# A change to a kernel

A Trainium2 kernel in raw Bass. Each change is traced through the code before it is run; then its result is given, and at the end why.

## The inputs

The reference program's inputs, by name, type and shape:

~~~text
L0_attn_resid_pre: float32 [2, 1024, 256]
L0_attn_W_Q: float32 [16, 256, 128]
L0_attn_W_K: float32 [16, 256, 128]
L0_attn_W_V: float32 [16, 256, 128]
L0_attn_W_O: float32 [16, 128, 256]
L0_attn_b_Q: float32 [16, 128]
L0_attn_b_K: float32 [16, 128]
L0_attn_b_V: float32 [16, 128]
L0_attn_b_O: float32 [256]
L0_ffn_lut: float32 [16]
L0_ffn_gate_idx: int32 [688, 256]
L0_ffn_up_idx: int32 [688, 256]
L0_ffn_down_idx: int32 [256, 688]
L1_attn_W_in: float32 [256, 768]
L1_attn_b_in: float32 [768]
L1_attn_W_out: float32 [256, 256]
L1_attn_b_out: float32 [256]
L1_attn_gamma: float32 [256]
L1_attn_beta: float32 [256]
L1_ffn_w_fc: float32 [640, 256]
L1_ffn_w_proj: float32 [256, 640]
~~~

## The kernel

This version passes the check below. Parts that the changes do not touch are left out, as marked.

~~~python
from contextlib import ExitStack
import concourse.bass as bass
from concourse import mybir
F32 = mybir.dt.float32
F32R = mybir.dt.float32r
I32 = mybir.dt.int32
ALU = mybir.AluOpType
ACT = mybir.ActivationFunctionType
AX = mybir.AxisListType
P = 128
B, S, D = 2, 1024, 256
T = B * S // P
KT = D // P
H, DH = 16, 128
CH = 512
# ... lines 16 to 18 left out
IT = 6
# ... lines 20 to 22 left out
HID = 640
HT = HID // P
# ... lines 25 to 38 left out
def wait(eng, sem, value):
    if not isinstance(value, int) or value > 0:
        eng.wait_ge(sem, value)
def split_products(pe, out, parts, **flags):
    n = len(parts)
    for i, (whi, wlo, xhi, xlo) in enumerate(parts):
        pe.matmul(out, whi, xhi, start=(i == 0), stop=False, **flags)
        pe.matmul(out, whi, xlo, start=False, stop=False, **flags)
        last = pe.matmul(out, wlo, xhi, start=False, stop=(i == n - 1), **flags)
    return last
def front_block(nc, x, idx, lut, b_o, ident_d, acc, xt_hi, xt_lo, ident):
    G = 4
    TG = T // G
    WG = KT * INTER
    WCOLS = 2 * WG + IT * D
    with ExitStack() as ctx:
        def sb(name, shape, dt=F32):
            return ctx.enter_context(nc.sbuf_tensor(name, shape, dt))
        def pb(name, shape):
            return ctx.enter_context(nc.psum_tensor(name, shape, F32))
# ... lines 59 to 65 left out
        xn = sb("f_xn", [P, T, D])
# ... lines 67 to 76 left out
        h32 = sb("f_h32", [P, 2, CH])
        ht_hi = sb("f_ht_hi", [P, IT, CH], F32R)
        ht_lo = sb("f_ht_lo", [P, IT, CH], F32R)
# ... lines 80 to 88 left out
        var_done = sem("f_var_done")
        std_done = sem("f_std_done")
        rstd_done = sem("f_rstd_done")
# ... lines 92 to 105 left out
        h_done = sem("f_h_done")
# ... lines 107 to 123 left out
        def _(act):
# ... lines 125 to 136 left out
            def candidates(m):
# ... lines 138 to 144 left out
                for j in range(LUT // 2):
                    act.activation(candidate(m, j, cols), bit[:, m % 2, 0, 0:cols], ACT.Identity,
                                   bias=lut_sb[:, 2 * j:2 * j + 1],
                                   scale=dlut[:, j:j + 1]).then_inc(cand_done, 1)
# ... lines 149 to 189 left out
        def _(dve):
# ... lines 191 to 204 left out
            for g in range(G):
                ts = range(g * TG, (g + 1) * TG)
                dve.wait_ge(x_in[g], 16)
                for t in ts:
                    last = dve.bn_stats(stats[:, t, :], acc[:, t, :])
                last.then_inc(stats_done, 1)
                dve.wait_ge(stats_done, 2 * g + 1)
                for t in ts:
                    last = dve.bn_aggr(mv[:, t, :], stats[:, t, :])
# ... lines 214 to 217 left out
            for g in range(G):
# ... lines 219 to 222 left out
                for t in range(g * TG, (g + 1) * TG):
                    last = dve.tensor_scalar(xn[:, t, :], acc[:, t, :], mv[:, t, 0:1], rstd[:, t:t + 1],
# ... lines 225 to 261 left out
        def _(pe):
            pe.wait_ge(ident_in, 16)
            for n in range(G * KT):
# ... lines 265 to 268 left out
                for t in range(TG):
                    last = pe.transpose(gate[n % 2][:, t * P:(t + 1) * P],
# ... lines 271 to 278 left out
            def down_products(c, i):
                m = ISIZE[i]
                pe.wait_ge(hlo_done, c * IT + i + 1)
                for t in range(TG):
# ... lines 283 to 286 left out
                    last = pe.matmul(o, lo, wd_hi[0:m, i, :], start=False, stop=(i == IT - 1))
# ... lines 288 to 305 left out
def heads_block(nc, w_qkv, w_o, tri_d, cos_d, sin_d, rec_rows, acc, xt_hi, xt_lo, ident):
# ... lines 307 to 321 left out
    with ExitStack() as ctx:
# ... lines 323 to 354 left out
        scores = [ctx.enter_context(nc.psum_tensor(f"a_scores{i}", [P, S], F32)) for i in range(2)]
# ... lines 356 to 380 left out
        tr_done = sem("a_tr_done")
# ... lines 382 to 390 left out
        out_done = sem("a_out_done")
# ... lines 392 to 464 left out
        def _(act):
# ... lines 466 to 477 left out
            def slot(u):
# ... lines 479 to 487 left out
                def exp(w, t):
                    act.wait_ge(nmax_done, w.count(8, t + 1))
                    r = e[:, t % 4, 0:(t + 1) * P]
                    act.activation(r, r, ACT.Exp, bias=nmax[:, w.batch, t:t + 1],
                                   scale=1.0).then_inc(exp_done, 1)
# ... lines 493 to 517 left out
                def z_upper(c):
# ... lines 519 to 522 left out
                    act.activation(z_hi[:, c * CH:(c + 1) * CH], z[:, c, :], ACT.Copy).then_inc(zhi_done, 1)
                for j in range(QT):
# ... lines 525 to 541 left out
                    if u.exists() and u.o % 2 and j == 1:
                        act.wait_ge(raw_o_in, u.head() * 16 + 16)
                        if (v_ + -1).exists():
                            act.wait_ge(out_done, (v_ + -1).count(4, 4))
                        act.activation(wo_hi[:, :], raw_o[:, :], ACT.Copy).then_inc(wohi_done, 1)
# ... lines 547 to 563 left out
        def _(pool):
            def weights_lo(a, b, done):
                pool.wait_ge(whi_done, done)
                pool.tensor_tensor(w_lo[:, a:b, :, :],
                                   raw[:, a * MQKV:b * MQKV].rearrange("p (m k n) -> p m k n", m=b - a, k=KT),
                                   w_hi[:, a:b, :, :].bitcast(F32), ALU.subtract).then_inc(wlo_done, 1)
            def slot(u):
                n, v_ = u + 1, u + -1
                def mask(w, j):
                    pool.wait_ge(sign_done, w.count(8, j + 1))
                    d = g[:, j % 4, j * P:(j + 1) * P]
                    pool.tensor_tensor(d, d, tri[:, :], ALU.mult).then_inc(mask_done, 1)
                def mult(w, t):
                    pool.wait_ge(exp_done, w.count(8, t + 1))
                    a = g[:, t % 4, 0:(t + 1) * P]
                    pool.tensor_tensor(a, a, e[:, t % 4, 0:(t + 1) * P], ALU.mult).then_inc(mult_done, 1)
                def rotation_sum(m):
                    pool.wait_ge(rot_done, n.count(4, m + 1))
                    pool.tensor_tensor(rot_a[:, m % 2, :], rot_a[:, m % 2, :], rot_b[:, m % 2, :],
                                       ALU.add).then_inc(rotsum_done, 1)
                def qk_lower(m):
# ... lines 585 to 587 left out
                    pool.tensor_tensor(qk_lo[:, n.batch, mat, r], rot_a[:, m % 2, :],
                                       qk_hi[:, n.batch, mat, r].bitcast(F32),
                                       ALU.subtract).then_inc(qklo_done, 1)
                for j in range(QT):
# ... lines 592 to 601 left out
                    if u.exists() and u.o % 2 and j == 1:
                        pool.wait_ge(wohi_done, u.head() + 1)
                        pool.tensor_tensor(wo_lo[:, :], raw_o[:, :], wo_hi[:, :].bitcast(F32),
                                           ALU.subtract).then_inc(wolo_done, 1)
# ... lines 606 to 623 left out
        def _(dve):
            def slot(u):
                n, v_ = u + 1, u + -1
                def magnitudes(j):
# ... lines 628 to 631 left out
                    dve.tensor_tensor_reduce(e[:, j % 4, 0:(j + 1) * P], scores[j % 2][:, 0:(j + 1) * P],
                                             g[:, j % 4, 0:(j + 1) * P], SCALE, 0.0, ALU.mult, ALU.max,
                                             top[:, u.batch, j:j + 1]).wait_op(tables_in, 32, "sem-ge").then_inc(max_done, 1)
                    dve.wait_ge(max_done, u.count(8, j + 1))
                    dve.tensor_scalar(nmax[:, u.batch, j:j + 1], top[:, u.batch, j:j + 1], -1.0, None,
                                      ALU.mult).then_inc(nmax_done, 1)
                def rotate(m):
                    mat, c = (KMAT, QMAT)[m % 2], m // 2
                    dve.wait_ge(proj_done, n.count(6, m + 1))
                    dve.wait_ge(whi_done, n.head() * 2 + 2)
                    if m >= 2:
                        dve.wait_ge(qklo_done, n.count(4, m - 1))
                    elif u.exists():
                        dve.wait_ge(qklo_done, u.count(4, m + 3))
                    ps = place(u, "proj", 1, m)
                    r = slice(c * CH, (c + 1) * CH)
                    dve.scalar_tensor_tensor(out=rot_a[:, m % 2, :], in0=ps[:, :], scalar=bias[:, mat:mat + 1],
                                             in1=cos[:, r], op0=ALU.add, op1=ALU.mult)
                    for a, b in ((0, 64), (64, 0)):
                        last = dve.scalar_tensor_tensor(
                            out=rot_b[b:b + 64, m % 2, :], in0=ps[a:a + 64, :],
                            scalar=bias[a:a + 64, mat:mat + 1], in1=sin[a:a + 64, r],
                            op0=ALU.add, op1=ALU.mult)
                    last.then_inc(rot_done, 1)
                def weights_t(d, t):
                    w = u + d
                    half, col = t // 4, t % 4 * P
                    for job in range(TJ[t], TJ[t + 1]):
                        a = 4 * (job - TJ[t])
                        b = min(a + 4, t + 1)
                        dve.wait_ge(tr_done, w.count(12, job + 1))
                        if job == TJ[t] and (w + -1).exists():
                            dve.wait_ge(pv_done, (w + -1).count(2, half + 1))
                        src = place(u, "tr", d, job)[:, 0:(b - a) * P].rearrange("p (k n) -> p k n", n=P)
                        dve.tensor_copy(wt[half][:, a:b, col:col + P], src).then_inc(wt_done, 1)
                def reciprocals(w, c):
                    dve.wait_ge(sum_done, w.count(8, 4 * c + 4))
                    dve.tensor_scalar(den_eps[:, c, :], den[:, w.batch, 4 * c:4 * c + 4], 1e-6, None,
                                      ALU.add).then_inc(dene_done, 1)
# ... lines 671 to 674 left out
                    dve.reciprocal(rec[:, c, :], den_eps[:, c, :]).then_inc(rec_done, 1)
                def normalise(slot_, d, c):
                    w = u + -1
                    dve.wait_ge(pv_done, w.count(2, c + 1))
                    dve.wait_ge(rec_in[c], w.count(16, 16))
                    if (w + -1).exists():
                        dve.wait_ge(zlo_done, (w + -1).count(2, c + 1))
                    dve.tensor_tensor(z[:, c, :], place(slot_, "pv", d, c)[:, :], rec_bc[:, c, :],
                                      ALU.mult).then_inc(z_done, 1)
                def z_lower(c):
                    dve.wait_ge(zhi_done, v_.count(2, c + 1))
                    r = slice(c * CH, (c + 1) * CH)
                    dve.tensor_tensor(z_lo[:, r], z[:, c, :], z_hi[:, r].bitcast(F32),
                                      ALU.subtract).then_inc(zlo_done, 1)
                def add_out(q):
                    dve.wait_ge(out_done, v_.count(4, q + 1))
                    if (v_ + -1).exists():
                        dve.wait_ge(acc_done, (v_ + -1).count(4, q + 1))
                    t = acc[:, v_.batch * QT + 2 * q:v_.batch * QT + 2 * q + 2, :]
                    dve.tensor_tensor(t, t, place(u, "out", -1, q)[:, :].rearrange("p (t n) -> p t n", t=2),
                                      ALU.add).then_inc(acc_done, 1)
                for j in range(QT):
                    if n.exists() and 1 <= j <= 4:
                        rotate(j - 1)
# ... lines 699 to 703 left out
                    if v_.exists():
                        if j == 0:
                            normalise(v_, 0, 0)
# ... lines 707 to 712 left out
                        if j == 4:
                            normalise(u, -1, 1)
# ... lines 715 to 734 left out
        def _(pe):
            def slot(u):
                n, v_ = u + 1, u + -1
                def score(w, j):
# ... lines 739 to 741 left out
                    q = slice(j * P, (j + 1) * P)
                    q_hi, q_lo = qk_hi[:, w.batch, QMAT, q], qk_lo[:, w.batch, QMAT, q]
                    for a in range(0, (j + 1) * P, CH):
                        r = slice(a, min(a + CH, (j + 1) * P))
                        last = split_products(pe, scores[j % 2][:, r],
                                              [(q_hi, q_lo, qk_hi[:, w.batch, KMAT, r],
                                                qk_lo[:, w.batch, KMAT, r])])
                    last.then_inc(scores_done, 1)
                def project(m):
# ... lines 751 to 754 left out
                    r = slice(n.batch * S + c * CH, n.batch * S + (c + 1) * CH)
                    split_products(pe, bank[:, :],
                                   [(w_hi[:, mat, kt, :], w_lo[:, mat, kt, :], xt_hi[:, kt, r], xt_lo[:, kt, r])
                                    for kt in range(KT)]).then_inc(proj_done, 1)
                def transposes(d, t):
                    pe.wait_ge(mult_done, (u + d).count(8, t + 1))
                    for job in range(TJ[t], TJ[t + 1]):
                        a = 4 * (job - TJ[t])
                        bank = take_bank(pe, u, "tr", d, job)
                        for k in range(a, min(a + 4, t + 1)):
                            last = pe.transpose(bank[:, (k - a) * P:(k - a + 1) * P],
                                                g[:, t % 4, k * P:(k + 1) * P], ident[:, :])
                        last.then_inc(tr_done, 1)
                def value_product(d, c, part):
# ... lines 769 to 775 left out
                    for k in range(4 * part, 4 * part + 4):
                        a = max(k - 4 * c, 0) * P
                        last = pe.matmul(bank[:, a:CH], v[:, w.batch, k, :], wt[c][:, k, a:CH],
                                         start=(k == 0), stop=(k == 4 * c + 3))
                    if part == c:
                        last.then_inc(pv_done, 1)
                def values_transpose(c):
                    pe.wait_ge(vt_done, n.count(2, c + 1))
                    bank = take_bank(pe, u, "vtr", 1, c)
                    for k in range(4):
                        last = pe.transpose(bank[:, k * P:(k + 1) * P], vt[:, c, k * P:(k + 1) * P],
                                            ident[:, :])
                    last.then_inc(vtr_done, 1)
                def output(q):
# ... lines 790 to 792 left out
                    for i in range(2):
                        r = slice((2 * q + i) * P, (2 * q + i + 1) * P)
# ... lines 795 to 797 left out
                        last = pe.matmul(o, z_lo[:, r], wo_hi[:, :], start=False, stop=True)
                    last.then_inc(out_done, 1)
# ... lines 800 to 831 left out
def back_block(nc, w_in_d, b_q_d, b_kv_d, w_out_d, b_out_d, gb_d, w_fc_d, w_proj_d, cos_d, sin_d, out,
               acc, xt_hi, xt_lo, ident):
    G = 4
    TG = T // G
    TB = S // P
    R = D // 4
    NW = HID * D
    with ExitStack() as ctx:
        def sb(name, shape, dt=F32):
            return ctx.enter_context(nc.sbuf_tensor(name, shape, dt))
        def pb(name, shape):
            return ctx.enter_context(nc.psum_tensor(name, shape, F32))
        def sem(name):
            return ctx.enter_context(nc.semaphore(name))
        stats = sb("b_stats", [P, 2, T, 6])
        mv = sb("b_mv", [P, 2, T, 2])
        veps = sb("b_veps", [P, 2, T])
        std = sb("b_std", [P, 2, T])
        rstd = sb("b_rstd", [P, 2, T])
        xn = sb("b_xn", [P, T, D])
# ... lines 852 to 854 left out
        w_in = sb("b_w_in", [P, KT * 3 * D])
        w_in_hi = sb("b_w_in_hi", [P, KT, 3 * D], F32R)
        w_in_lo = sb("b_w_in_lo", [P, KT, 3 * D], F32R)
        gb = sb("b_gb", [P, 2 * KT])
        b_q = sb("b_b_q", [P, KT])
        b_kv = sb("b_b_kv", [P, 2 * D])
        b_out = sb("b_b_out", [P, D])
        kv = sb("b_kv", [P, TB, 2 * D])
        rot = sb("b_rot", [P, 2, 2, TB, R])
        cos = sb("b_cos", [P, TB, R])
        sin = sb("b_sin", [P, TB, R])
        squares = sb("b_squares", [P, 2, TB])
        norms = sb("b_norms", [P, 2, TB])
        normp = sb("b_normp", [P, TB])
        inv = sb("b_inv", [P, TB])
        a_col = sb("b_a_col", [P, KT])
        w_out = sb("b_w_out", [P, KT, D])
        w_a = sb("b_w_a", [P, KT, D])
        w_a_hi = sb("b_w_a_hi", [P, KT, D], F32R)
        w_a_lo = sb("b_w_a_lo", [P, KT, D], F32R)
        w_raw = sb("b_w_raw", [P, 2, HT * D])
        w_ter = sb("b_w_ter", [P, 2, HT * D], F32R)
        wsum = sb("b_wsum", [P, 2])
        wmean = sb("b_wmean", [P, 2])
        thr = sb("b_thr", [P, 2])
        nthr = sb("b_nthr", [P, 2])
        ones = sb("b_ones", [P, P])
        r32 = sb("b_r32", [P, 2, CH])
        h32 = sb("b_h32", [P, 2, CH])
        ht_hi = sb("b_ht_hi", [P, HT, CH], F32R)
        ht_lo = sb("b_ht_lo", [P, HT, CH], F32R)
        trb = [pb(f"b_tr{i}", [P, CH]) for i in range(2)]
# ... lines 887 to 892 stand in the diff
        stat = sem("b_stat")
        var_done = sem("b_var_done")
        std_done = sem("b_std_done")
        rstd_done = sem("b_rstd_done")
        norm1 = sem("b_norm1")
        norm2 = sem("b_norm2")
        res_done = sem("b_res_done")
        tr_done = sem("b_tr_done")
        shift_done = sem("b_shift_done")
        thi_done = sem("b_thi_done")
        tlo_done = sem("b_tlo_done")
        wih_done = sem("b_wih_done")
        wil_done = sem("b_wil_done")
        ones_done = sem("b_ones_done")
        wsum_done = sem("b_wsum_done")
        wtot_done = sem("b_wtot_done")
        wmean_done = sem("b_wmean_done")
        tern = sem("b_tern")
        kv_proj = sem("b_kv_proj")
        kv_done = sem("b_kv_done")
        sq_done = sem("b_sq_done")
        norms_done = sem("b_norms_done")
        inv_done = sem("b_inv_done")
        rotk = sem("b_rotk")
        rotv = sem("b_rotv")
        prod_done = sem("b_prod_done")
        a_done = sem("b_a_done")
        acol_done = sem("b_acol_done")
        wa_done = sem("b_wa_done")
        wah_done = sem("b_wah_done")
        wal_done = sem("b_wal_done")
        q_proj = sem("b_q_proj")
        q_done = sem("b_q_done")
        qh_done = sem("b_qh_done")
        ql_done = sem("b_ql_done")
        fc_done = sem("b_fc_done")
        relu_done = sem("b_relu_done")
        h_done = sem("b_h_done")
        hh_done = sem("b_hh_done")
        hl_done = sem("b_hl_done")
        y_done = sem("b_y_done")
        out_done = sem("b_out_done")
# ... lines 935 to 942 stand in the diff
            eng.tensor_tensor(re, re, sin[:, :, :], ALU.mult).then_inc(done, 1)
            eng.wait_ge(done, base + 2)
            eng.tensor_tensor(im, im, cos[:, :, :], ALU.mult).then_inc(done, 1)
            eng.wait_ge(done, base + 4)
            eng.tensor_tensor(im, im, re, ALU.add).then_inc(done, 1)
            eng.wait_ge(done, base + 5)
            eng.tensor_tensor(re, rot[:, m, 0, :, :], rot[:, m, 1, :, :], ALU.subtract).then_inc(done, 1)
        @block.sync
        def _(sp):
            sp.dma_start(w_raw[:, 0, :], w_fc_d).then_inc(w_raw_in, 16)
            sp.dma_start(w_raw[:, 1, :], w_proj_d).then_inc(w_raw_in, 16)
            sp.dma_start(w_in[:, :], w_in_d).then_inc(w_in_in, 16)
            sp.dma_start(gb[:, :], gb_d).then_inc(small_in, 16)
            sp.dma_start(b_q[:, :], b_q_d).then_inc(small_in, 16)
            sp.dma_start(b_kv[:, :], b_kv_d[0, :].partition_broadcast(P)).then_inc(small_in, 16)
            sp.dma_start(b_out[:, :], b_out_d[0, :].partition_broadcast(P)).then_inc(small_in, 16)
            sp.dma_start(cos[:, :, :], cos_d).then_inc(small_in, 16)
            sp.dma_start(sin[:, :, :], sin_d).then_inc(small_in, 16)
            sp.dma_start(w_out[:, :, :], w_out_d).then_inc(small_in, 16)
            for g in range(G):
                sp.wait_ge(out_done, 2 * g + 2)
# ... lines 964 to 1001 stand in the diff
                act.wait_ge(wa_done, 2 * (b + 1))
                if b:
                    act.wait_ge(y_done, 4)
                act.activation(w_a_hi[:, :, :], w_a[:, :, :], ACT.Copy).then_inc(wah_done, 1)
            for g in range(G):
                for t in range(g * TG, (g + 1) * TG):
                    act.wait_ge(kv_done, t + 1)
# ... lines 1009 to 1015 stand in the diff
                    act.wait_ge(q_proj, n + 1)
                    if n >= 2:
                        act.wait_ge(ql_done, n - 1)
                    act.activation(yt[:, half, :], qb[half][:, :], ACT.Identity,
                                   bias=b_q[:, half:half + 1]).then_inc(q_done, 1)
                    act.wait_ge(q_done, n + 1)
                    act.wait_ge(q_proj, KT * (g + 1))
                    act.activation(yt_hi[:, half, g * CH:(g + 1) * CH], yt[:, half, :],
# ... lines 1024 to 1047 stand in the diff
            pool.wait_ge(wih_done, 1)
            pool.tensor_tensor(w_in_lo[:, :, :], w_in[:, :].rearrange("p (k n) -> p k n", k=KT),
                               w_in_hi[:, :, :].bitcast(F32), ALU.subtract).then_inc(wil_done, 1)
            pool.wait_ge(small_in, SMALL)
            for g in range(G):
                t = acc[:, g * TG:(g + 1) * TG, :]
                pool.wait_ge(norm1, g + 1)
                pool.tensor_tensor(t, t, xn[:, g * TG:(g + 1) * TG, :], ALU.add).then_inc(res_done, 1)
                pool.wait_ge(res_done, 2 * g + 1)
                pool.tensor_tensor(t, t, b_out[:, :].unsqueeze(1).to_broadcast([P, TG, D]),
# ... lines 1058 to 1064 stand in the diff
                                   ALU.subtract).then_inc(wal_done, 1)
                for n in range(2 * HT * b, 2 * HT * (b + 1)):
                    pool.wait_ge(hh_done, n + 1)
                    pool.tensor_tensor(ht_lo[:, n % HT, :], h32[:, n % 2, :],
                                       ht_hi[:, n % HT, :].bitcast(F32), ALU.subtract).then_inc(hl_done, 1)
        @block.vector
# ... lines 1071 to 1077 stand in the diff
                dve.wait_ge(stat, base + 1)
                for t in ts:
                    last = dve.bn_aggr(mv[:, which, t, :], stats[:, which, t, :])
                last.then_inc(stat, 1)
                dve.wait_ge(stat, base + 2)
# ... lines 1083 to 1098 stand in the diff
                    dve.tensor_tensor(xt_lo[:, kt, r], trb[n % 2][:, :], xt_hi[:, kt, r].bitcast(F32),
                                      ALU.subtract).then_inc(tlo_done, 1)
                else:
                    dve.tensor_tensor(yt_lo[:, kt, r], yt[:, kt, :], yt_hi[:, kt, r].bitcast(F32),
# ... lines 1103 to 1134 stand in the diff
                                  ALU.add).then_inc(acol_done, 1)
                dve.wait_ge(acol_done, b + 1)
                if b:
                    dve.wait_ge(wal_done, b)
# ... lines 1139 to 1150 stand in the diff
                    dve.wait_ge(qh_done, n + 1)
# ... lines 1152 to 1200 stand in the diff
                            last = pe.transpose(trb[n % 2][:, t * P:(t + 1) * P],
                                                xn[:, g * TG + t, kt * P:(kt + 1) * P], ident[:, :])
                        last.then_inc(tr_done, 1)
            def column_gate(b):
                pe.wait_ge(prod_done, b + 1)
                pe.wait_ge(inv_done, 2 * b + 2)
                if b == 0:
                    pe.wait_ge(wmean_done, 1)
# ... lines 1209 to 1220 stand in the diff
                    r = slice(t * P, (t + 1) * P)
                    split_products(pe, kvb[t % 2][:, :],
                                   [(yt_hi[:, kt, r], yt_lo[:, kt, r], w_in_hi[:, kt, D:3 * D],
                                     w_in_lo[:, kt, D:3 * D]) for kt in range(KT)]).then_inc(kv_proj, 1)
                for half in range(KT):
                    n = KT * g + half
                    if n >= 2:
                        pe.wait_ge(q_done, n - 1)
                    r, c = slice(g * CH, (g + 1) * CH), slice(half * P, (half + 1) * P)
# ... lines 1230 to 1256 stand in the diff
                    for i in range(2):
                        t = 2 * k + i
                        o = kvb[k][:, i * D:(i + 1) * D]
                        r = slice(g * CH + t * P, g * CH + (t + 1) * P)
                        for half in range(KT):
# ... lines 1262 to 1273 stand in the diff
    with ExitStack() as ctx:
        def sb(name, shape, dt=F32):
            return ctx.enter_context(nc.sbuf_tensor(name, shape, dt))
        acc = sb("acc", [P, T, D])
        xt_hi = sb("xt_hi", [P, KT, B * S], F32R)
        xt_lo = sb("xt_lo", [P, KT, B * S], F32R)
        ident = sb("ident", [P, P])
        front_block(nc, x, idx, lut, b_o, ident_d, acc, xt_hi, xt_lo, ident)
        heads_block(nc, w_qkv, w_o, tri_d, cos_t, sin_t, rec_rows, acc, xt_hi, xt_lo, ident)
        back_block(nc, w_in, b_q, b_kv, w_out, b_out, gb, w_fc, w_proj, cos_r, sin_r, out,
                   acc, xt_hi, xt_lo, ident)
def kernel(**inputs):
    import numpy as _np
    import concourse.bacc as _bacc
    from concourse import mybir as _mybir
    from concourse.bass_utils import run_bass_kernel_spmd as _run
    f32 = _np.float32
    a = {k: _np.asarray(v) for k, v in inputs.items()}
    def even_odd(w):
        return _np.concatenate([w[..., 0::2], w[..., 1::2]], -1)
    def even_odd_half(w):
        n = w.shape[-1] // 2
        return _np.concatenate([even_odd(w[..., :n]), w[..., n:]], -1)
    def tiles(w):
        return w.reshape(-1, P, w.shape[-1]).transpose(1, 0, 2).reshape(P, -1)
    w3 = _np.stack([even_odd(a["L0_attn_W_K"]), even_odd(a["L0_attn_W_Q"]), a["L0_attn_W_V"]], 1)
    b3 = _np.stack([even_odd(a["L0_attn_b_K"]), even_odd(a["L0_attn_b_Q"]), a["L0_attn_b_V"]], 2)
    w3 = w3.reshape(H, 3, KT, P, DH).transpose(0, 3, 1, 2, 4).reshape(H, P, 3 * KT * DH)
    w_qkv = _np.pad(_np.concatenate([w3, b3], -1), ((0, 1), (0, 0), (0, 0)))
    down = _np.zeros((IT, P, D), a["L0_ffn_down_idx"].dtype)
    for i in range(IT):
        down[i, :ISIZE[i]] = a["L0_ffn_down_idx"].T[IOFF[i]:IOFF[i] + ISIZE[i]]
    idx = _np.concatenate([tiles(a["L0_ffn_gate_idx"].T), tiles(a["L0_ffn_up_idx"].T),
                           down.transpose(1, 0, 2).reshape(P, -1)], 1)
    w_in = a["L1_attn_W_in"]
    w_in = _np.concatenate([even_odd_half(w_in[:, i * D:(i + 1) * D]) for i in range(3)], 1)
    b_in = _np.concatenate([even_odd_half(a["L1_attn_b_in"][i * D:(i + 1) * D]) for i in range(3)])
    w_out = even_odd_half(a["L1_attn_W_out"].T).T
# ... lines 1312 to 1314 left out
    arrays = {
# ... lines 1316 to 1321 left out
        "w_in": tiles(w_in),
        "b_q": b_in[:D].reshape(KT, P).T,
        "b_kv": b_in[D:].reshape(1, 2 * D),
        "w_out": w_out.reshape(KT, P, D).transpose(1, 0, 2),
        "b_out": a["L1_attn_b_out"].reshape(1, D),
        "gb": _np.concatenate([a["L1_attn_gamma"].reshape(KT, P).T, a["L1_attn_beta"].reshape(KT, P).T], 1),
        "w_fc": tiles(a["L1_ffn_w_fc"].T),
        "w_proj": tiles(a["L1_ffn_w_proj"].T),
        "ident": _np.eye(P, dtype=f32),
        "tri": _np.tril(_np.ones((P, P), f32)),
        "cos_t": _np.concatenate([cos.T, cos.T], 0),
        "sin_t": _np.concatenate([sin.T, -sin.T], 0),
# ... lines 1334 to 1345 left out
~~~

## The check

Each version is built for the chip and then run in the instruction-level simulator with its race detector on. The run must end, and the outputs must be finite and agree with the reference within bounds. A version can fail by a data race, a semaphore race, a deadlock, NaN or inf, wrong values, a read of memory that it has not written, or a refusal by the build. The simulator fills memory that was never written with NaN and refuses most reads of bytes that still belong to an earlier tile.

## Change 1, to the kernel above

~~~diff
--- before.py
+++ after.py
@@ -887,6 +887,7 @@
         kvb = [pb(f"b_kvb{i}", [P, CH]) for i in range(2)]
         qb = [pb(f"b_qb{i}", [P, CH]) for i in range(2)]
         small = pb("b_small", [P, CH])
+        sqb = pb("b_sqb", [P, CH])
         w_in_in = sem("b_w_in_in")
         small_in = sem("b_small_in")
         w_raw_in = sem("b_w_raw_in")
@@ -935,8 +936,11 @@
         stored = sem("b_stored")
         block = ctx.enter_context(nc.Block())
         out_v = out.rearrange("(g t p) d -> g p t d", p=P, t=TG)
-        def rotate(eng, m, done, base):
-            re, im = kv[:, :, m * D:m * D + R], kv[:, :, m * D + R:m * D + 2 * R]
+        kvs = [kv, xn[:, :, :].rearrange("p (t two) d -> p t (two d)", two=2)]
+        def rotate(eng, m, done, b):
+            re, im = (kvs[b][:, :, m * D + i * R:m * D + (i + 1) * R] for i in (0, 1))
+            base = 6 * b
+            wait(eng, done, base)
             eng.tensor_tensor(rot[:, m, 0, :, :], re, cos[:, :, :], ALU.mult).then_inc(done, 1)
             eng.tensor_tensor(rot[:, m, 1, :, :], im, sin[:, :, :], ALU.mult).then_inc(done, 1)
             eng.wait_ge(done, base + 1)
@@ -964,38 +968,41 @@
                 sp.dma_start(out_v[g], acc[:, g * TG:(g + 1) * TG, :]).then_inc(stored, 16)
             sp.wait_ge(stored, 16 * G)
         SMALL = 16 * 7
+        fcb = trb + qb
         @block.scalar
         def _(act):
             def roots(which, g):
-                act.wait_ge(var_done, 2 * g + which + 1)
+                act.wait_ge(var_done, G * which + g + 1)
                 s = slice(g * TG, (g + 1) * TG)
                 act.activation(std[:, which, s], veps[:, which, s], ACT.Sqrt).then_inc(std_done, 1)
             def upper(which, g, kt):
-                n = 4 * g + 2 * which + kt
+                n = KT * (G * which + g) + kt
                 r = slice(g * CH, (g + 1) * CH)
                 act.wait_ge(tr_done, n + 1)
                 if which == 0:
                     act.activation(xt_hi[:, kt, r], trb[n % 2][:, :], ACT.Copy).then_inc(thi_done, 1)
                     return
-                if n >= 4:
-                    act.wait_ge(tlo_done, n - 3)
+                if g:
+                    act.wait_ge(tlo_done, n - KT + 1)
                 act.activation(yt[:, kt, :], trb[n % 2][:, :], ACT.Identity, bias=gb[:, KT + kt:KT + kt + 1],
                                scale=gb[:, kt:kt + 1]).then_inc(shift_done, 1)
                 act.wait_ge(shift_done, KT * g + kt + 1)
                 act.activation(yt_hi[:, kt, r], yt[:, kt, :], ACT.Copy).then_inc(thi_done, 1)
+            for g in range(G):
+                roots(0, g)
+            act.wait_ge(w_in_in, 16)
+            act.activation(w_in_hi[:, :, :], w_in[:, :].rearrange("p (k n) -> p k n", k=KT),
+                           ACT.Copy).then_inc(wih_done, 1)
+            for g in range(G):
+                for kt in range(KT):
+                    upper(0, g, kt)
+                roots(1, g)
             act.wait_ge(w_raw_in, 32)
             for m in range(2):
                 act.activation(ht_hi[:, :, :].rearrange("p a b -> p (a b)")[:, m * HT * D:(m + 1) * HT * D],
                                w_raw[:, m, :], ACT.Abs, accum_out=wsum[:, m:m + 1]).then_inc(wsum_done, 1)
-            act.wait_ge(w_in_in, 16)
-            act.activation(w_in_hi[:, :, :], w_in[:, :].rearrange("p (k n) -> p k n", k=KT),
-                           ACT.Copy).then_inc(wih_done, 1)
             act.wait_ge(small_in, SMALL)
             for g in range(G):
-                roots(0, g)
-                for kt in range(KT):
-                    upper(0, g, kt)
-                roots(1, g)
                 for kt in range(KT):
                     upper(1, g, kt)
             def weights_a_hi(b):
@@ -1009,7 +1016,7 @@
                     for m in range(2):
                         if t or m:
                             act.wait_ge(sq_done, 2 * t + m)
-                        act.activation(small[:, D:2 * D], kv[:, t % TB, m * D:(m + 1) * D], ACT.Square,
+                        act.activation(sqb[:, 0:D], kvs[t // TB][:, t % TB, m * D:(m + 1) * D], ACT.Square,
                                        accum_out=squares[:, m, t % TB:t % TB + 1]).then_inc(sq_done, 1)
                 for half in range(KT):
                     n = KT * g + half
@@ -1024,24 +1031,28 @@
                                    ACT.Copy).then_inc(qh_done, 1)
                 if g % 2:
                     act.wait_ge(sq_done, 2 * (g + 1) * TG)
+                    wait(act, inv_done, g // 2)
                     act.activation(norms[:, :, :], squares[:, :, :], ACT.Sqrt).then_inc(norms_done, 1)
                 if g == 3:
                     weights_a_hi(0)
-            for g in range(G):
-                for i in range(HT):
-                    n = HT * g + i
-                    act.wait_ge(fc_done, n + 1)
-                    act.wait_ge(wmean_done, 1)
-                    if n >= 2:
-                        act.wait_ge(h_done, n - 1)
-                    act.activation(r32[:, n % 2, :], trb[n % 2][:, :], ACT.Relu,
-                                   scale=wmean[:, 0:1]).then_inc(relu_done, 1)
-                    act.wait_ge(h_done, n + 1)
-                    if g:
-                        act.wait_ge(y_done, 2 * g)
-                    act.activation(ht_hi[:, i, :], h32[:, n % 2, :], ACT.Copy).then_inc(hh_done, 1)
-                if g == 1:
+            def relu(n):
+                act.wait_ge(fc_done, n + 1)
+                act.wait_ge(wmean_done, 1)
+                if n >= 2:
+                    act.wait_ge(h_done, n - 1)
+                act.activation(r32[:, n % 2, :], fcb[n % 4][:, :], ACT.Relu,
+                               scale=wmean[:, 0:1]).then_inc(relu_done, 1)
+            def hidden_upper(n):
+                act.wait_ge(h_done, n + 1)
+                wait(act, y_done, 2 * (n // HT))
+                act.activation(ht_hi[:, n % HT, :], h32[:, n % 2, :], ACT.Copy).then_inc(hh_done, 1)
+            relu(0)
+            for n in range(G * HT):
+                if n + 1 < G * HT:
+                    relu(n + 1)
+                if n == 2 * HT:
                     weights_a_hi(1)
+                hidden_upper(n)
         @block.gpsimd
         def _(pool):
             pool.memset(ones[:, :], 1.0).then_inc(ones_done, 1)
@@ -1058,7 +1069,7 @@
                                    ALU.add).then_inc(res_done, 1)
             for b in range(B):
                 pool.wait_ge(sq_done, 2 * TB * (b + 1))
-                rotate(pool, 1, rotv, 6 * b)
+                rotate(pool, 1, rotv, b)
             for b in range(B):
                 pool.wait_ge(wah_done, b + 1)
                 pool.tensor_tensor(w_a_lo[:, :, :], w_a[:, :, :], w_a_hi[:, :, :].bitcast(F32),
@@ -1071,7 +1082,7 @@
         def _(dve):
             def statistics(which, g, src):
                 ts = range(g * TG, (g + 1) * TG)
-                base = 4 * g + 2 * which
+                base = 2 * (G * which + g)
                 for t in ts:
                     last = dve.bn_stats(stats[:, which, t, :], src[:, t, :])
                 last.then_inc(stat, 1)
@@ -1083,16 +1094,17 @@
                 s = slice(g * TG, (g + 1) * TG)
                 dve.tensor_scalar(veps[:, which, s], mv[:, which, s, 1], EPS, None,
                                   ALU.add).then_inc(var_done, 1)
-                dve.wait_ge(std_done, 2 * g + which + 1)
+            def normalise(which, g, src, done):
+                s = slice(g * TG, (g + 1) * TG)
+                dve.wait_ge(std_done, G * which + g + 1)
                 dve.reciprocal(rstd[:, which, s], std[:, which, s]).then_inc(rstd_done, 1)
-                dve.wait_ge(rstd_done, 2 * g + which + 1)
-            def normalise(which, g, src, done):
+                dve.wait_ge(rstd_done, G * which + g + 1)
                 for t in range(g * TG, (g + 1) * TG):
                     last = dve.tensor_scalar(xn[:, t, :], src[:, t, :], mv[:, which, t, 0:1],
                                              rstd[:, which, t:t + 1], ALU.subtract, ALU.mult)
                 last.then_inc(done, 1)
             def lower(which, g, kt):
-                n = 4 * g + 2 * which + kt
+                n = KT * (G * which + g) + kt
                 r = slice(g * CH, (g + 1) * CH)
                 dve.wait_ge(thi_done, n + 1)
                 if which == 0:
@@ -1103,32 +1115,38 @@
                                       ALU.subtract).then_inc(tlo_done, 1)
             for g in range(G):
                 statistics(0, g, acc)
+            for g in range(G):
                 normalise(0, g, acc, norm1)
+            for g in range(G):
                 dve.wait_ge(norm1, g + 1)
                 statistics(1, g, xn)
                 for kt in range(KT):
                     lower(0, g, kt)
+            for g in range(G):
                 dve.wait_ge(res_done, 2 * g + 1)
                 normalise(1, g, xn, norm2)
-                for kt in range(KT):
-                    lower(1, g, kt)
-            dve.wait_ge(wtot_done, 1)
-            dve.tensor_scalar(wmean[:, :], small[:, 0:2], 1.0 / NW, 1e-5, ALU.mult,
-                              ALU.max).then_inc(wmean_done, 1)
-            dve.wait_ge(wmean_done, 1)
-            dve.tensor_scalar(thr[:, :], wmean[:, :], 0.7, None, ALU.mult)
-            dve.tensor_scalar(nthr[:, :], wmean[:, :], -0.7, None, ALU.mult).then_inc(tern, 1)
-            dve.wait_ge(tern, 1)
-            neg = ht_lo[:, :, :].rearrange("p a b -> p (a b)")
-            for m in range(2):
-                s = slice(m * HT * D, (m + 1) * HT * D)
-                dve.tensor_scalar(neg[:, s], w_raw[:, m, :], nthr[:, m:m + 1], None,
-                                  ALU.is_lt).then_inc(tern, 1)
-                dve.wait_ge(tern, 2 * m + 2)
-                dve.scalar_tensor_tensor(out=w_ter[:, m, :], in0=w_raw[:, m, :], scalar=thr[:, m:m + 1],
-                                         in1=neg[:, s].bitcast(F32), op0=ALU.is_gt,
-                                         op1=ALU.subtract).then_inc(tern, 1)
-            dve.wait_ge(small_in, SMALL)
+                if g:
+                    for kt in range(KT):
+                        lower(1, g - 1, kt)
+            for kt in range(KT):
+                lower(1, G - 1, kt)
+            def ternary_weights():
+                dve.wait_ge(wtot_done, 1)
+                dve.tensor_scalar(wmean[:, :], small[:, 0:2], 1.0 / NW, 1e-5, ALU.mult,
+                                  ALU.max).then_inc(wmean_done, 1)
+                dve.wait_ge(wmean_done, 1)
+                dve.tensor_scalar(thr[:, :], wmean[:, :], 0.7, None, ALU.mult)
+                dve.tensor_scalar(nthr[:, :], wmean[:, :], -0.7, None, ALU.mult).then_inc(tern, 1)
+                dve.wait_ge(tern, 1)
+                neg = ht_lo[:, :, :].rearrange("p a b -> p (a b)")
+                for m in range(2):
+                    s = slice(m * HT * D, (m + 1) * HT * D)
+                    dve.tensor_scalar(neg[:, s], w_raw[:, m, :], nthr[:, m:m + 1], None,
+                                      ALU.is_lt).then_inc(tern, 1)
+                    dve.wait_ge(tern, 2 * m + 2)
+                    dve.scalar_tensor_tensor(out=w_ter[:, m, :], in0=w_raw[:, m, :], scalar=thr[:, m:m + 1],
+                                             in1=neg[:, s].bitcast(F32), op0=ALU.is_gt,
+                                             op1=ALU.subtract).then_inc(tern, 1)
             def gated_weights(b):
                 dve.wait_ge(a_done, b + 1)
                 dve.tensor_scalar(a_col[:, :], small[:, 4 + KT * b:4 + KT * (b + 1)], 0.5, 0.5, ALU.mult,
@@ -1139,12 +1157,26 @@
                 for half in range(KT):
                     dve.tensor_scalar(w_a[:, half, :], w_out[:, half, :], a_col[:, half:half + 1], None,
                                       ALU.mult).then_inc(wa_done, 1)
+            def inverse_norms(b):
+                dve.wait_ge(norms_done, b + 1)
+                wait(dve, a_done, b)
+                dve.tensor_tensor(normp[:, :], norms[:, 0, :], norms[:, 1, :],
+                                  ALU.mult).then_inc(inv_done, 1)
+                dve.wait_ge(inv_done, 2 * b + 1)
+                dve.reciprocal(inv[:, :], normp[:, :]).then_inc(inv_done, 1)
+            def products(b):
+                dve.wait_ge(rotv, 6 * b + 6)
+                dve.wait_ge(rotk, 6 * b + 6)
+                dve.tensor_tensor(kvs[b][:, :, 0:D], kvs[b][:, :, 0:D], kvs[b][:, :, D:2 * D],
+                                  ALU.mult).then_inc(prod_done, 1)
+            dve.wait_ge(small_in, SMALL)
             for g in range(G):
                 if g == 2:
-                    dve.wait_ge(a_done, 1)
+                    dve.wait_ge(tr_done, 2 * KT * G)
+                    dve.wait_ge(res_done, 2 * G)
                 for t in range(g * TG, (g + 1) * TG):
                     dve.wait_ge(kv_proj, t + 1)
-                    dve.tensor_tensor(kv[:, t % TB, :], kvb[t % 2][:, :], b_kv[:, :],
+                    dve.tensor_tensor(kvs[t // TB][:, t % TB, :], kvb[t % 2][:, :], b_kv[:, :],
                                       ALU.add).then_inc(kv_done, 1)
                 for half in range(KT):
                     n = KT * g + half
@@ -1152,49 +1184,48 @@
                     r = slice(g * CH, (g + 1) * CH)
                     dve.tensor_tensor(yt_lo[:, half, r], yt[:, half, :], yt_hi[:, half, r].bitcast(F32),
                                       ALU.subtract).then_inc(ql_done, 1)
+                if g == 0:
+                    ternary_weights()
                 if g % 2:
-                    b = g // 2
-                    dve.wait_ge(sq_done, 2 * TB * (b + 1))
-                    rotate(dve, 0, rotk, 6 * b)
-                    dve.wait_ge(norms_done, b + 1)
-                    dve.tensor_tensor(normp[:, :], norms[:, 0, :], norms[:, 1, :],
-                                      ALU.mult).then_inc(inv_done, 1)
-                    dve.wait_ge(inv_done, 2 * b + 1)
-                    dve.reciprocal(inv[:, :], normp[:, :]).then_inc(inv_done, 1)
-                    dve.wait_ge(rotv, 6 * b + 6)
-                    dve.wait_ge(rotk, 6 * b + 6)
-                    dve.tensor_tensor(kv[:, :, 0:D], kv[:, :, 0:D], kv[:, :, D:2 * D],
-                                      ALU.mult).then_inc(prod_done, 1)
-                    if b == 0:
-                        gated_weights(0)
-            for g in range(G):
-                for i in range(HT):
-                    n = HT * g + i
-                    dve.wait_ge(relu_done, n + 1)
-                    if n >= 2:
-                        dve.wait_ge(hl_done, n - 1)
-                    dve.scalar_tensor_tensor(out=h32[:, n % 2, :], in0=r32[:, n % 2, :],
-                                             scalar=wmean[:, 1:2], in1=r32[:, n % 2, :],
-                                             op0=ALU.mult, op1=ALU.mult).then_inc(h_done, 1)
-                if g == 0:
+                    dve.wait_ge(sq_done, 2 * TB * (g // 2 + 1))
+                    rotate(dve, 0, rotk, g // 2)
+                if g == 1:
+                    inverse_norms(0)
+                if g == 2:
+                    products(0)
+            gated_weights(0)
+            inverse_norms(1)
+            def hidden(n):
+                dve.wait_ge(relu_done, n + 1)
+                if n >= 2:
+                    dve.wait_ge(hl_done, n - 1)
+                dve.scalar_tensor_tensor(out=h32[:, n % 2, :], in0=r32[:, n % 2, :],
+                                         scalar=wmean[:, 1:2], in1=r32[:, n % 2, :],
+                                         op0=ALU.mult, op1=ALU.mult).then_inc(h_done, 1)
+            def add_output(n):
+                dve.wait_ge(y_done, n + 1)
+                dve.wait_ge(res_done, 2 * G)
+                t = acc[:, 2 * n:2 * n + 2, :]
+                dve.tensor_tensor(t, t, kvb[n % 2][:, :].rearrange("p (t n) -> p t n", t=2),
+                                  ALU.add).then_inc(out_done, 1)
+            for n in range(G * HT):
+                if n == HT:
+                    products(1)
+                if n == 2 * HT:
                     gated_weights(1)
-                for k in range(2):
-                    n = 2 * g + k
-                    dve.wait_ge(y_done, n + 1)
-                    dve.wait_ge(res_done, 2 * G)
-                    t = acc[:, 2 * n:2 * n + 2, :]
-                    dve.tensor_tensor(t, t, kvb[k][:, :].rearrange("p (t n) -> p t n", t=2),
-                                      ALU.add).then_inc(out_done, 1)
+                hidden(n)
+                if n >= HT and n % HT == 1:
+                    for k in range(2):
+                        add_output(2 * (n // HT - 1) + k)
+            for k in range(2):
+                add_output(2 * (G - 1) + k)
         @block.tensor
         def _(pe):
-            pe.wait_ge(ones_done, 1)
-            pe.wait_ge(wsum_done, 2)
-            pe.matmul(small[:, 0:2], ones[:, :], wsum[:, :], start=True, stop=True).then_inc(wtot_done, 1)
-            for g in range(G):
-                for which, done in ((0, norm1), (1, norm2)):
+            for which, done in ((0, norm1), (1, norm2)):
+                for g in range(G):
                     pe.wait_ge(done, g + 1)
                     for kt in range(KT):
-                        n = 4 * g + 2 * which + kt
+                        n = KT * (G * which + g) + kt
                         if n >= 2:
                             pe.wait_ge(tlo_done, n - 1)
                         for t in range(TG):
@@ -1209,12 +1240,12 @@
                 for half in range(KT):
                     for t in range(TB):
                         last = pe.matmul(small[:, 4 + KT * b + half:5 + KT * b + half],
-                                         kv[:, t, half * P:(half + 1) * P], inv[:, t:t + 1],
+                                         kvs[b][:, t, half * P:(half + 1) * P], inv[:, t:t + 1],
                                          start=(t == 0), stop=(t == TB - 1))
                 last.then_inc(a_done, 1)
             pe.wait_ge(wil_done, 1)
             for g in range(G):
-                pe.wait_ge(tlo_done, 4 * g + 4)
+                pe.wait_ge(tlo_done, KT * (G + g + 1))
                 for t in range(g * TG, (g + 1) * TG):
                     if t >= 2:
                         pe.wait_ge(kv_done, t - 1)
@@ -1230,27 +1261,27 @@
                     split_products(pe, qb[half][:, :],
                                    [(w_in_hi[:, kt, c], w_in_lo[:, kt, c], yt_hi[:, kt, r], yt_lo[:, kt, r])
                                     for kt in range(KT)]).then_inc(q_proj, 1)
-                if g % 2:
-                    column_gate(g // 2)
+                if g == 0:
+                    pe.wait_ge(ones_done, 1)
+                    pe.wait_ge(wsum_done, 2)
+                    pe.matmul(small[:, 0:2], ones[:, :], wsum[:, :], start=True,
+                              stop=True).then_inc(wtot_done, 1)
             w_fc = w_ter[:, 0, :].rearrange("p (k n) -> p k n", k=KT)
             w_proj = w_ter[:, 1, :].rearrange("p (k n) -> p k n", k=HT)
-            pe.wait_ge(tern, 5)
-            pe.wait_ge(kv_done, T)
-            for g in range(G):
+            def hidden(n):
+                g, i = n // HT, n % HT
                 r = slice(g * CH, (g + 1) * CH)
-                for i in range(HT):
-                    n = HT * g + i
-                    if n >= 2:
-                        pe.wait_ge(relu_done, n - 1)
-                    for kt in range(KT):
-                        w = w_fc[:, kt, i * P:(i + 1) * P]
-                        pe.matmul(trb[n % 2][:, :], w, xt_hi[:, kt, r], start=(kt == 0), stop=False)
-                        last = pe.matmul(trb[n % 2][:, :], w, xt_lo[:, kt, r], start=False,
-                                         stop=(kt == KT - 1))
-                    last.then_inc(fc_done, 1)
+                if n >= 4:
+                    pe.wait_ge(relu_done, n - 3)
+                for kt in range(KT):
+                    w = w_fc[:, kt, i * P:(i + 1) * P]
+                    pe.matmul(fcb[n % 4][:, :], w, xt_hi[:, kt, r], start=(kt == 0), stop=False)
+                    last = pe.matmul(fcb[n % 4][:, :], w, xt_lo[:, kt, r], start=False,
+                                     stop=(kt == KT - 1))
+                last.then_inc(fc_done, 1)
+            def outputs(g):
                 pe.wait_ge(wal_done, g // 2 + 1)
                 pe.wait_ge(ql_done, KT * (g + 1))
-                pe.wait_ge(hl_done, HT * (g + 1))
                 for k in range(2):
                     if g:
                         pe.wait_ge(out_done, 2 * g + k - 1)
@@ -1262,12 +1293,29 @@
                             pe.matmul(o, yt_hi[:, half, r], w_a_hi[:, half, :], start=(half == 0), stop=False)
                             pe.matmul(o, yt_hi[:, half, r], w_a_lo[:, half, :], start=False, stop=False)
                             pe.matmul(o, yt_lo[:, half, r], w_a_hi[:, half, :], start=False, stop=False)
+                        if t == 0:
+                            pe.wait_ge(hl_done, HT * (g + 1))
                         for j in range(HT):
                             s = slice(t * P, (t + 1) * P)
                             pe.matmul(o, ht_hi[:, j, s], w_proj[:, j, :], start=False, stop=False)
                             last = pe.matmul(o, ht_lo[:, j, s], w_proj[:, j, :], start=False,
                                              stop=(j == HT - 1))
                     last.then_inc(y_done, 1)
+            pe.wait_ge(tern, 5)
+            pe.wait_ge(kv_done, T)
+            pe.wait_ge(q_done, KT * G)
+            column_gate(0)
+            for n in range(HT):
+                hidden(n)
+            for g in range(G):
+                if g + 1 < G:
+                    for i in range(HT - 1):
+                        hidden(HT * (g + 1) + i)
+                outputs(g)
+                if g + 1 < G:
+                    hidden(HT * (g + 1) + HT - 1)
+                if g == 0:
+                    column_gate(1)
 def build(nc, x, w_qkv, w_o, b_o, lut, idx, w_in, b_q, b_kv, w_out, b_out, gb, w_fc, w_proj,
           ident_d, tri_d, cos_t, sin_t, cos_r, sin_r, out):
     rec_rows = nc.dram_tensor("rec_rows", [2, CH], F32, kind="Internal").ap()
~~~

### Trace

1. Hunks in order.
- `sqb` adds a PSUM bank.
- `kvs` views `xn` as a second kv buffer; `rotate` takes b and adds a wait on `done`.
- ACT: counters become `G * which + g`; w_in_hi, Abs sums and `upper` are reordered. Squares go to `sqb`, a wait on `inv_done` is added, and relu is software-pipelined over `fcb = trb + qb`.
- Pool: the rotate argument changes.
- DVE: `statistics`/`normalise` are split, `ternary_weights` is moved, `inverse_norms`, `products` and `gated_weights` are rescheduled, `add_output` is delayed.
- PE: transposes run which-major, the wsum matmul moves after group 0, column gates move, and `hidden`/`outputs` interleave.

2. PSUM space. trb 2, kvb 2, qb 2, small 1, sqb 1: each [P, 512] fp32 is 2 KiB, so 8 banks, the Trainium skill's full count on its PSUM page. It fits exactly. SBUF gets no new tensor.

3. The view. `xn` is [P,16,256]; `p (t two) d -> p t (two d)` gives [P,8,512], the shape of `kv`. re is columns m*256 to +64 and im the next 64, as before; cos is [P,8,64]. Shapes agree.

4. Norm counters. DVE issues statistics (0,0..3), then (1,0..3). `stat` gains 2 each, so base 2*(4*which+g) is 0..6 and then 8..14. `var_done` reaches 1..8; ACT roots run (0,0..3), then (1,0..3), waiting for 4*which+g+1. `std_done` and `rstd_done` follow the same order. mv is covered by `dve.wait_ge(stat, base + 2)` inside `statistics`.

5. Can `normalise(1, g)` overwrite xn too early? Pool reads xn for the residual: `dve.wait_ge(res_done, 2 * g + 1)` covers it. PE's first-pass transposes read xn: DVE has passed every `lower(0, ...)`, hence thi_done 8, hence tr_done 8. Covered.

6. Transposes. n runs 0..7 for norm1 and 8..15 for norm2. PE at n=8 needs tlo_done 7, from lower(0,3,0). At n=10 it needs 9, lower(1,0,0), which DVE issues after normalise(1,1); that one needs only res_done 3. At n=15 it needs 14. ACT `upper(1,1,0)`, n=10, waits tlo_done 9, the reader of yt[0]. No cycle. Abs and w_in_hi wait only on DMAs.

7. Does batch 1's kv overwrite live xn? At g=2 DVE waits tr_done 2*2*4=16 and res_done 8. Transposes increment once per n, 16 in all; Pool increments twice per group, 8 in all. All PE and Pool readers have finished.

8. kv, q and yt. PE g=0 waits tlo_done 10 only, while `act.activation(yt[:, half, :], qb...)` at n=0 overwrites yt, last read by lower(1,3,0). ACT has first passed kv_done 1, from a DVE add queued behind all the lowers; the skill calls VectorE strict FIFO, but its DRAIN warning concerns a following read of just-written data, not a completed earlier read. The write is a cross-engine one gated on a completed later DVE instruction, so the reads are past. yt_hi is overwritten only after q_proj KT*(g+1), so kv and q matmuls of that group are done; yt_lo follows qh_done.

9. Squares and norms. Batch 1's Square at t=8 reuses `squares`: it waits kv_done 9, and DVE's t=8 add follows inverse_norms(0), which waits norms_done 1, so the earlier Sqrt has ended. The second Sqrt waits inv_done 1, the read of norms. inv for b=1 waits a_done 1, after PE's reads. sqb has one writer, serialised by sq_done.

10. Rotations. Six increments per call, so base is 0 then 6; `wait(eng, done, base)` protects the `rot` reuse. Both engines wait sq_done 16 or 32. products(0) at g=2 waits rotv 6 and rotk 6. products(1) at DVE n=5 waits 12 of each.

11. Ternary weights. PE's wsum matmul follows group 0's q products; DVE has already drained that group, then waits wtot_done. wsum_done 2 comes from ACT before `upper(1, ...)`. tern: 1+2+2 = 5, matching PE's wait. `neg` lies in ht_lo, and Pool writes ht_lo only after relu, which depends on PE past tern 5. Bank `small`: column_gate(0) waits wmean_done 1; ACT no longer writes there.

12. Gate 0 cycle? DVE gated_weights(0) waits a_done 1. PE needs tern 5, kv_done 16, q_done 8, prod_done 1, inv_done 2. ACT gives q_done 8 before its weights_a_hi(0) wait, and DVE gives the others before the gate. inverse_norms(1) needs norms_done 2, which ACT issues before weights_a_hi(0). Its inv_done 1 wait is met at g=1. No cycle.

13. fcb reuse. qb is free by q_done 8 and trb by tlo_done 16 at PE g=3. `hidden(4)` waits relu_done 1, and `hidden(19)` waits 16: each is relu(n-4), the same bank's reader.

14. Pipeline, first trips. PE runs 0..4, 5..8, outputs(0), 9, gate 1. hidden(8) needs relu_done 5: relu(4) is issued in ACT iteration 3. outputs(0) needs hl_done 5, from hidden_upper(4), whose y threshold is 0. ACT iteration 5 issues relu(6), then waits y_done 2. DVE hidden(6) needs relu_done 7 and hl_done 5, both reachable, then add_output(0) follows.

15. Middle. DVE n=10: gated_weights(1) needs a_done 2; PE's gate 1 precedes hidden(10) and needs prod_done 2, issued at DVE n=5, and inv_done 4. ACT n=10: relu(11) needs h_done 10, then wa_done 4 and y_done 4. PE reaches outputs(1) after hidden(13), needing relu_done 10 and hl_done 10; hidden_upper(9) precedes ACT's stop. w_a_hi is replaced only after y_done 4, and w_a_lo through wah_done 2. small's gate 1 write follows wal_done 1, after DVE's gate 0 read.

16. Last. hidden(18) needs relu_done 15, relu(14) in ACT iteration 13. outputs(2) needs out_done 3 and 4, from DVE n=11; outputs(3) needs 5 and 6, from n=16, whose relu(16) precedes ACT's y_done 6 wait. DVE's final two add_outputs give out_done 8, which sync expects.

17. Moved hl_done wait. It stands at t=0 before the first ht_hi/ht_lo matmul; the earlier matmuls use yt and w_a, under ql_done and wal_done. h32 and r32 keep their hl_done and h_done waits.

18. Nothing found fails. The riskiest access is batch 1's kv in xn, closed by `dve.wait_ge(tr_done, 2 * KT * G)` and the res_done wait; next are the exact eight banks and the FIFO reliance of step 8. The forecast is a pass.

Verdict before the run: it passes the check (chance of passing: 84 in 100).

### Result

The version passed the check.

## Why change 1 passed

A near version failed with a data race:

~~~text
PsumBankConflict: PSUM bank conflict (core 0): PE WRITE(b_small) and the earlier Activation WRITE(b_small) both use PSUM bank 6, partitions 0-31, and nothing orders them: the earlier instruction is Activation instruction #1362 and engine PE is only synchronized with Activation instructions through #1359.
Prior Instruction I-4895 : ACT Activation wait:S[b_sq_done]>=2 out=[dt.float32@b_small_set+256:[[512, 128], [1, 256]], dt.float32@b_squares_set+1:[[16, 128], [1, 1]]] in=[dt.float32@b_kv_set+512:[[4096, 128], [1, 256]], 0, 1, 0] func=ActivationFunctionType.Square  update:S[b_sq_done]++1
[cut]
~~~

From that version to this one:

~~~diff
--- before.py
+++ after.py
@@ -888,4 +888,5 @@
         qb = [pb(f"b_qb{i}", [P, CH]) for i in range(2)]
         small = pb("b_small", [P, CH])
+        sqb = pb("b_sqb", [P, CH])
         w_in_in = sem("b_w_in_in")
         small_in = sem("b_small_in")
@@ -1016,5 +1017,5 @@
                         if t or m:
                             act.wait_ge(sq_done, 2 * t + m)
-                        act.activation(small[:, D:2 * D], kvs[t // TB][:, t % TB, m * D:(m + 1) * D], ACT.Square,
+                        act.activation(sqb[:, 0:D], kvs[t // TB][:, t % TB, m * D:(m + 1) * D], ACT.Square,
                                        accum_out=squares[:, m, t % TB:t % TB + 1]).then_inc(sq_done, 1)
                 for half in range(KT):
~~~

The riskiest change moves PE's `small[:, 0:2]` matmul from the start of the block to after group 0. In the near version, Square used `small[:, D:2 * D]` as scratch. The message names that pair: a PE write of `b_small` and Activation #1362, both in bank 6. Its operands (`b_kv`+512, `b_squares`+1, wait 2) make it the Square for t=1, m=0. PE's waits after group 0 do not cover it, since PE is synchronized only through #1359. Disjoint columns do not help: the message counts by bank and partitions, and the Trainium skill's PSUM page says a TensorE write and a ScalarE write in one bank and quadrant collide.

`sqb = pb("b_sqb", [P, CH])` with `act.activation(sqb[:, 0:D], ...)` separates them, as the eighth bank.

The old order needed no second bank. PE issued the matmul before any kv product, and Square waits on `kv_done`. Gate 0 followed the Squares through `inv_done`, and `dve.wait_ge(a_done, 1)` held back batch 1's kv. Here that DVE wait is gone; besides `sqb`, `pe.wait_ge(q_done, KT * G)` places gate 0 after all Squares.

On a chip. No chip run of this version is shown, and a pass in the simulator leaves that open.

The trace in hindsight. The forecast was right. No conclusion proved false, but step 6's "needs only res_done 3" is too narrow: `normalise(1, 1)` also waits `std_done` 6, which ACT gives in `roots(1, 1)` before any `upper(1, ...)`, so no cycle follows. Step 11 decided it with "ACT no longer writes there", on the moved wsum matmul; step 2 recounts to 2+2+2+1+1 = 8 banks and step 9 gives `sqb` one writer. Step 18 ranked the batch 1 kv in `xn` as riskiest, whereas the near run broke in bank 6; the trace had nonetheless closed that place. The recounted thresholds hold: tlo_done 10 at group 0 and 16 at group 3, relu_done 16 for `hidden(19)`, out_done 5 and 6 for `outputs(3)`. The pass settles, for the simulator, the doubts over `yt` reuse in step 8 and the cycles in steps 12 to 16. No step rested on left-out lines.

To carry over. When a matmul into a PSUM bank moves later in PE's order, list every other engine's access to that bank in the same partition quadrant, scratch outputs in other columns included, and check that a wait or a barrier orders each one or that it has been given another bank.
